# A change to a kernel

A Trainium2 kernel in raw Bass. Each change is traced through the code before it is run; then its result is given, and at the end why.

## The kernel

This version passes the check below. Parts that the changes do not touch are left out, as marked.

~~~python
import numpy as np
from contextlib import ExitStack
import concourse.bass as bass
from concourse import mybir
F32 = mybir.dt.float32
I32 = mybir.dt.int32
I16 = mybir.dt.int16
BF16 = mybir.dt.bfloat16
ALU = mybir.AluOpType
ACT = mybir.ActivationFunctionType
AX = mybir.AxisListType
BIG = 2.0 ** 99
EPS = 1e-5
T = 8
BE = 128 * T
BIAS = 6
W = 42
SL = 4
# ... lines 19 to 27 left out
        self.peel = (self.blocks - 3) % 3
        self.smax = W + self.blocks + -(-(n + 1) // W) + 3 + 3
        assert self.idle + W <= self.nc and self.smax <= 512
class At:
    def __init__(self, i, c):
        self.i, self.c = i, c
    def __add__(self, d):
        return At(self.i, self.c + d)
    def __sub__(self, d):
        return At(self.i, self.c - d)
    @property
    def slot(self):
        return self.c % 3
    def times(self, k, add):
        return self.i * k + (self.c // 3 * k + add)
    def value(self):
        return self.i * 3 + self.c
# ... lines 45 to 48 left out
def build(nc, z, a, ctx):
    B, NCOL, NT, SM = z.blocks, z.nc, z.tiles, z.smax
    N = z.n
    def sb(name, shape, dt=F32):
        return ctx.enter_context(nc.sbuf_tensor(name, shape, dt))
    def pb(name, shape, dt=F32):
        return ctx.enter_context(nc.psum_tensor(name, shape, dt))
    def sem(name):
        return ctx.enter_context(nc.semaphore(name))
    XR = sb("XR", [128, NT, 64])
    WK = sb("WK", [128, NT, 64])
    hT = sb("hT", [65, NCOL])
# ... lines 61 to 72 stand in the diff
    cmat = sb("cmat", [128, W])
    cmb = sb("cmb", [128, W], BF16)
    idb = sb("idb", [128, 128], BF16)
    e0 = sb("e0", [64, 1])
    f0 = sb("f0", [128, 1])
# ... lines 78 to 95 left out
    stg = sb("stg", [128, SL, 4, 192])
    stq = sb("stq", [128, SL, 4, 192], BF16)
    rq = sb("rq", [128, SL, 4, 64])
    Gall = sb("Gall", [128, 3 * T * 128])
    G = [Gall[:, 128 * T * u:128 * T * u + 128 * T].rearrange("p (j c) -> p j c", c=128) for u in range(3)]
# ... lines 101 to 131 left out
    pE = [pb(f"pE{u}", [128, T * 64]) for u in range(3)]
    pY = pb("pY", [128, 512])
    pQ = pb("pQ", [128, 512])
    pS = pb("pS", [128, 512])
    pG = pb("pG", [128, 512])
# ... lines 137 to 142 left out
        return nc.dram_tensor(name, shape, dt, kind="Internal").ap()
    PT = dram("PT", [NCOL, 192], BF16)
    D16 = dram("D16", [B, BE], I16)
    KV = [dram(f"KV{l}", [NCOL, 128]) for l in range(3)]
    QT = [dram(f"QT{l}", [NCOL, 192], BF16) for l in range(3)]
    def place(names):
        return {n: k + 1 for k, n in enumerate(names)}
    def row(v, m):
        return v.rearrange("(a m) -> a m", a=1) if m else v
    s_w = sem("weights_landed")
    s_x = sem("x_landed")
    s_fl = sem("firsts_landed")
    s_dw = sem("dst_landed")
    s_dn = sem("narrow_dst_stored")
    s_o = sem("out_landed")
    su_V, su_P, su_G = sem("setup_V"), sem("setup_P"), sem("setup_G")
# ... lines 159 to 165 left out
                + [f"flg{u}" for u in range(3)] + [f"one{u}" for u in range(3)])
    pSP = place(["t0", "d0", "t1", "d1", "f0", "s0", "s1", "g0", "g1"])
    pSG = place(["ident0", "cmat0", "e00", "ones", "ident", "cmat", "e0", "row", "iota", "hone", "acc"])
    idle = float(z.idle)
    def sync_setup(e):
# ... lines 171 to 190 stand in the diff
    def scalar_setup(e):
        e.dma_start(fl[:, 0, :], a["dst_first"]).then_inc(s_fl, 16)
        e.dma_start(fl[:, 1, :], a["dst_last"]).then_inc(s_fl, 16)
    def pool_setup(e):
        e.memset(ident[:, :], 0.0).then_inc(su_G, 1)
# ... lines 196 to 199 left out
        e.affine_select(out=ident[:, :], in_=ident[:, :], compare_op=ALU.not_equal, fill=1.0,
                        base=0, pattern=[[-1, 128]], channel_multiplier=1).then_inc(su_G, 1)
        e.affine_select(out=cmat[:, :], in_=cmat[:, :], compare_op=ALU.not_equal, fill=1.0,
                        base=-127, pattern=[[128, W]], channel_multiplier=1).then_inc(su_G, 1)
# ... lines 204 to 208 left out
        e.memset(hT[64:65, :], 1.0).then_inc(su_G, 1)
        e.wait_ge(su_G, pSG["hone"])
        e.memset(acc[:, :], 0.0).then_inc(su_G, 1)
    def vector_setup(e):
# ... lines 213 to 216 left out
        e.tensor_copy(idb[:, :], ident[:, :]).then_inc(su_V, 1)
# ... lines 218 to 220 left out
        e.tensor_tensor(wi[:, 0, :], fl[:, 1, :], fl[:, 0, :], ALU.subtract).then_inc(su_V, 1)
# ... lines 222 to 224 left out
        e.tensor_scalar(wi[:, 1, :], wf[:, 0, :], 1.0 / W, None, ALU.mult).then_inc(su_V, 1)
# ... lines 226 to 228 left out
        e.scalar_tensor_tensor(wf[:, 0, :], wf[:, 1, :], -float(W), wf[:, 0, :], ALU.mult, ALU.add).then_inc(su_V, 1)
        e.wait_ge(su_V, pSV["rest"])
        e.tensor_scalar(wf[:, 2, :], wf[:, 0, :], 0.0, None, ALU.is_lt).then_inc(su_V, 1)
        e.tensor_scalar(wf[:, 3, :], wf[:, 0, :], float(W), None, ALU.is_ge).then_inc(su_V, 1)
# ... lines 233 to 237 left out
        e.tensor_tensor(pe_[:, 0, 0:B], wf[:, 1, :], wf[:, 3, :], ALU.add).then_inc(su_V, 1)
        e.wait_ge(su_V, pSV["windows"])
        e.tensor_tensor(pe_[:, 0, 0:B], pe_[:, 0, 0:B], wf[:, 2, :], ALU.subtract).then_inc(su_V, 1)
        e.wait_ge(su_V, pSV["fix"])
        e.tensor_scalar(pe_[:, 0, 0:B], pe_[:, 0, 0:B], 1.0, None, ALU.add).then_inc(su_V, 1)
        e.wait_ge(su_V, pSV["windows1"])
        e.tensor_tensor_scan(pe_[:, 1, 1:B + 1], pe_[:, 3, 0:B], pe_[:, 0, 0:B], 0.0,
                             ALU.mult, ALU.add).then_inc(su_V, 1)
        e.wait_ge(su_V, pSV["scan"])
        e.scalar_tensor_tensor(pe_[:, 2, 0:B], pe_[:, 1, 0:B], -float(W), flf[:, 0, :],
                               ALU.mult, ALU.add).then_inc(su_V, 1)
        e.wait_ge(su_V, pSV["delta"])
        e.tensor_tensor(pe_[:, 0, 0:B - 1], pe_[:, 2, 1:B], pe_[:, 2, 0:B - 1], ALU.subtract).then_inc(su_V, 1)
# ... lines 251 to 253 left out
        e.tensor_copy(pcol[0:HB, :, :], pQ[0:HB, 0:4].rearrange("p (a b) -> p a b", a=2)).then_inc(su_V, 1)
        e.tensor_copy(f0[:, :], pQ[:, 4:5]).then_inc(su_V, 1)
        e.wait_ge(su_V, pSV["pcol"])
        for k in range(2):
            e.tensor_scalar(cmp_[0:HB, k, :], iof[0:HB, :], pcol[0:HB, 0, k:k + 1], None,
                            ALU.is_ge).then_inc(su_V, 1)
            e.tensor_scalar(dlh[0:HB, k, :], ones[0:HB, :], pcol[0:HB, 1, k:k + 1], None,
                            ALU.mult).then_inc(su_V, 1)
        e.wait_ge(su_P, pSP["g1"])
        e.wait_ge(su_V, pSV["f0"])
        e.scalar_tensor_tensor(bf[:, :], iof[:, :], float(W), pG[:, 0:SM], ALU.mult, ALU.add).then_inc(su_V, 1)
        e.wait_ge(su_V, pSV["base"])
        e.tensor_scalar(bf[:, :], bf[:, :], f0[:, 0:1], idle, ALU.add, ALU.min).then_inc(su_V, 1)
        e.tensor_scalar(cmp_[:, 0, :], pS[:, 0:SM], float(B), idle, ALU.is_ge, ALU.mult).then_inc(su_V, 1)
# ... lines 268 to 271 left out
        e.tensor_scalar(tbl[:, 0, :], pS[:, 0:SM], float(B - 1), None, ALU.min).then_inc(su_V, 1)
        e.tensor_scalar(n3[:, 0, :], iof[0:1, :], 3.0, 4.0 + z.peel, ALU.mult, ALU.add).then_inc(su_V, 1)
# ... lines 274 to 276 left out
        e.tensor_reduce(n3[:, 1, 0:1], n3[:, 0, :], AX.X, ALU.add).then_inc(su_V, 1)
# ... lines 278 to 289 left out
        e.tensor_scalar(pmf[:, 1:2], pmf[:, 0:1], float(W), -float(W), ALU.is_ge, ALU.mult).then_inc(su_V, 1)
        e.tensor_scalar(pmf[:, 2:3], pmf[:, 0:1], 2.0 * W, -float(W), ALU.is_ge, ALU.mult).then_inc(su_V, 1)
        e.wait_ge(su_V, pSV["row2"])
        e.tensor_tensor(pmf[:, 3:4], pmf[:, 1:2], pmf[:, 2:3], ALU.add).then_inc(su_V, 1)
        e.wait_ge(su_V, pSV["row12"])
        e.tensor_tensor(pmf[:, 0:1], pmf[:, 0:1], pmf[:, 3:4], ALU.add).then_inc(su_V, 1)
        e.tensor_scalar(cmp_[:, 1, 0:W + 1], iof[:, 0:W + 1], 3.0, None, ALU.mult).then_inc(su_V, 1)
        e.wait_ge(su_V, pSV["thirds"])
        e.tensor_scalar(cmp_[:, 1, 0:W + 1], cmp_[:, 1, 0:W + 1], pmf[:, 4:5], None, ALU.is_le).then_inc(su_V, 1)
        e.wait_ge(su_V, pSV["below"])
        e.tensor_reduce(pmf[:, 4:5], cmp_[:, 1, 0:W + 1], AX.X, ALU.add).then_inc(su_V, 1)
        e.wait_ge(su_V, pSV["third"])
        e.tensor_scalar(bfp[:, :], bf[:, :], pmf[:, 4:5], -1.0, ALU.add, ALU.add).then_inc(su_V, 1)
# ... lines 303 to 309 left out
    def tensor_setup(e):
        e.wait_ge(su_V, pSV["step0"])
        e.wait_ge(su_G, pSG["iota"])
        for k in range(2):
            e.matmul(pQ[0:HB, k:k + 1], pe_[:, 1, 1 + k:B + 1:2], ones[0:1, 0:1],
                     start=True, stop=True).then_inc(su_P, 1)
            e.matmul(pQ[0:HB, 2 + k:3 + k], pe_[:, 0, k:B:2], ones[0:1, 0:1],
                     start=True, stop=True).then_inc(su_P, 1)
        e.matmul(pQ[:, 4:5], ones[0:1, :], flf[:, 0, 0:1], start=True, stop=True).then_inc(su_P, 1)
        e.wait_ge(su_V, pSV["dlh1"])
        for k in range(2):
            e.matmul(pS[:, 0:SM], ones[0:HB, :], cmp_[0:HB, k, :],
                     start=k == 0, stop=k == 1).then_inc(su_P, 1)
        for k in range(2):
            e.matmul(pG[:, 0:SM], dlh[0:HB, k, :], cmp_[0:HB, k, :],
                     start=k == 0, stop=k == 1).then_inc(su_P, 1)
    NG = -(-NT // 4)
# ... lines 327 to 348 stand in the diff
        elif tables:
            rounds = [([c] if c < NG else [], [c - 1] if 1 <= c <= NG else [], [c - 2] if c >= 2 else [])
# ... lines 351 to 388 stand in the diff
            for n, (fo, co, ta) in enumerate(rounds):
                if folds:
                    for c in fo:
                        fold_P(e, c)
                if norm:
# ... lines 394 to 435 stand in the diff
            for n, (fo, co, ta) in enumerate(rounds):
                if norm:
                    for c in co:
                        columns_A(e, c)
                    if fo:
                        ts = slice(4 * fo[0], min(4 * fo[-1] + 4, NT))
# ... lines 442 to 484 stand in the diff
                e.wait_ge(s, v)
            for n, (fo, co, ta) in enumerate(rounds):
                if folds:
                    for c in fo:
# ... lines 489 to 523 stand in the diff
            if folds:
                e.wait_ge(own["V"], pV[end_V, fo[-1]])
            e.tensor_reduce(st[:, 0, ts], XR[:, ts, :], AX.X, ALU.add).then_inc(own["V"], 1)
            e.wait_ge(own["V"], pV["sum", n])
            e.tensor_scalar(st[:, 0, ts], st[:, 0, ts], 1.0 / 64, None, ALU.mult).then_inc(own["V"], 1)
            e.wait_ge(own["V"], pV["mean", n])
            e.tensor_tensor(WK[:, ts, :], XR[:, ts, :], wide[0], ALU.subtract).then_inc(own["V"], 1)
            e.wait_ge(own["V"], pV["cen", n])
            e.tensor_tensor(SQ[:, ts, :], WK[:, ts, :], WK[:, ts, :], ALU.mult).then_inc(own["V"], 1)
            e.wait_ge(own["V"], pV["sq", n])
            e.tensor_reduce(st[:, 1, ts], SQ[:, ts, :], AX.X, ALU.add).then_inc(own["V"], 1)
            e.wait_ge(own["V"], pV["ssq", n])
            e.tensor_scalar(st[:, 1, ts], st[:, 1, ts], 1.0 / 64, EPS, ALU.mult, ALU.add).then_inc(own["V"], 1)
            e.wait_ge(own["A"], pA["std", n])
# ... lines 538 to 557 stand in the diff
        H, C = heads, 64 // heads
        scale = 1.0 / float(np.sqrt(np.float32(C)))
        att = kind == "att"
        AR = 64 + H
        if att:
            order = {
                "V": ["B fhi", "B fm", "B flo", "B cr", "A kj", "A vj", "A prod", "A alpha", "B X", "B Mhi", "B Mm",
                      "B Mlo", "B df", "Z cont", "Z last", "A flag", "Z O", "B d1", "B d", "C facc", "C acc",
                      "A scan", "Z OT", "B vals"],
# ... lines 567 to 569 left out
        else:
            order = {
                "V": ["C acc", "Z O", "Z OT"],
# ... lines 573 to 576 left out
        prog = {k: sem(f"{name}_{k}") for k in "VPA"}
        s_i = [sem(f"{name}_i{u}") for u in range(3)]
        s_e = [sem(f"{name}_e{u}") for u in range(3)]
        s_l = [sem(f"{name}_l{u}") for u in range(3)]
        s_g = [sem(f"{name}_g{u}") for u in range(3)] if att else None
        s_d = None if att else [sem(f"{name}_d{u}") for u in range(3)]
# ... lines 583 to 587 left out
        def val(k, o, s):
            t4 = s + (BIAS - lead[stage[k][o]])
            return t4.times(3 * K[k], 0) + (t4.c % 3) * K[k] + pos[k][o] + 1
        def after(e, k, o, s):
            e.wait_ge(prog[k], val(k, o, s))
        def hold(e):
            e.sem_inc(spare, 1)
        def ge16(e, sems, per, s):
            e.wait_ge(sems[s.slot], s.times(16 * per, 16 * per))
# ... lines 597 to 617 left out
        def v_cont(e, s):
            u, before = s.slot, (s - 1).slot
# ... lines 620 to 761 left out
        def p_Mn(e, s, j):
# ... lines 763 to 768 left out
            lhs = cmb[:, :] if j == T else Ob[u][:, j, :]
# ... lines 770 to 902 left out
        def tensor_step(e, t, on):
            pP = prog["P"]
            zt, at, bt, ct = t + 2, t + 1, t, t - 1
            if not att:
                if "A" in on:
                    p_e0(e, at).then_inc(pP, 1)
                else:
                    missing(e, "P", t, "e", "e")
                if "B" in on:
                    for j in range(T - 1):
                        p_agg(e, bt, j)
                    p_agg(e, bt, T - 1).then_inc(pP, 1)
                else:
                    missing(e, "P", t, "agg7", "agg7")
                if "A" in on:
                    for j in range(T - 1):
                        p_q(e, at, j)
                    p_q(e, at, T - 1).then_inc(pP, 1)
# ... lines 921 to 923 left out
            if "B" in on:
                p_Fb(e, bt).then_inc(pP, 1)
# ... lines 926 to 928 left out
                p_Mn(e, bt, T).then_inc(pP, 1)
            else:
                missing(e, "P", t, "Fb", "Mn")
            if "A" in on:
                for j in range(T - 1):
                    p_q(e, at, j)
                p_q(e, at, T - 1).then_inc(pP, 1)
            else:
                missing(e, "P", t, "q", "q")
            if "C" in on:
# ... lines 939 to 941 left out
                p_agg(e, ct, 3).then_inc(pP, 1)
                for j in range(4, T - 1):
                    p_agg(e, ct, j)
                p_agg(e, ct, T - 1).then_inc(pP, 1)
            else:
                missing(e, "P", t, "agg3", "agg7")
            if "A" in on:
                p_aT(e, at).then_inc(pP, 1)
            else:
                missing(e, "P", t, "aT", "aT")
            if "B" in on:
                for j in range(T - 1):
                    p_Me(e, bt, j)
                p_Me(e, bt, T - 1).then_inc(pP, 1)
            else:
                missing(e, "P", t, "Me", "Me")
            if "Z" in on:
                p_e0(e, zt)
                p_e1(e, zt).then_inc(pP, 1)
            else:
                missing(e, "P", t, "e", "e")
        def scalar_step(e, t, on):
            pA = prog["A"]
            zt, at, bt = t + 2, t + 1, t
            if "A" in on:
                a_tb(e, at).then_inc(pA, 1)
            else:
                missing(e, "A", t, "tb", "tb")
            if "B" in on:
                a_fb(e, bt).then_inc(pA, 1)
                a_fbw(e, bt).then_inc(pA, 1)
            else:
                missing(e, "A", t, "fb", "fbw")
            if "Z" in on:
                a_lb(e, zt).then_inc(pA, 1)
            else:
                missing(e, "A", t, "lb", "lb")
            if "B" in on:
                a_w(e, bt).then_inc(pA, 1)
            else:
                missing(e, "A", t, "w", "w")
            if "Z" in on:
                a_Ob(e, zt).then_inc(pA, 1)
# ... lines 985 to 989 left out
            e.sem_inc(prog["A"], (BIAS - 2) * K["A"])
# ... lines 991 to 1007 left out
        def count_of(e):
            return e.value_load(ntr[0:1, 0:1], min_val=1, max_val=(SM - 3 - z.peel) // 3)
# ... lines 1010 to 1014 left out
            e.sem_inc(prog["V"], (BIAS - 2) * K["V"])
# ... lines 1016 to 1029 left out
        def tensor(e, begin):
            for s, v in begin:
                e.wait_ge(s, v)
            e.sem_inc(prog["P"], (BIAS - 2) * K["P"])
# ... lines 1034 to 1039 left out
            with e.Fori(0, n) as i:
                for c in range(1 + z.peel, 4 + z.peel):
                    tensor_step(e, At(i, c), "ZABC")
            tensor_step(e, At(n, 1 + z.peel), "ABC")
            tensor_step(e, At(n, 2 + z.peel), "BC")
            tensor_step(e, At(n, 3 + z.peel), "C")
            e.wait_ge(prog["P"], val_end("P", n))
            hold(e)
        def scalar(e, begin):
            for s, v in begin:
                e.wait_ge(s, v)
            e.sem_inc(prog["A"], (BIAS - 2) * K["A"])
            n = count_of(e)
# ... lines 1053 to 1055 left out
            for c in range(1, 1 + z.peel):
                scalar_step(e, At(0, c), "ZABC")
            with e.Fori(0, n) as i:
                for c in range(1 + z.peel, 4 + z.peel):
                    scalar_step(e, At(i, c), "ZABC")
            scalar_step(e, At(n, 1 + z.peel), "ABC")
            scalar_step(e, At(n, 2 + z.peel), "BC")
            scalar_step(e, At(n, 3 + z.peel), "C")
            e.wait_ge(prog["A"], val_end("A", n))
            hold(e)
        def block_of(e, s):
            return e.value_load(tbl[0:1, 0, bass.ds(s.value(), 1)], min_val=0, max_val=B - 1)
        def load_ids(e, s, b=None):
            u = s.slot
            b = block_of(e, s) if b is None else b
            if att:
                after(e, "V", "cont", s - 2)
                if not (isinstance(s.i, int) and s.c < 3):
                    hold(e)
                    ge16(e, s_g, T, s - 3)
            else:
                after(e, "V", "O", s - 3)
                hold(e)
            e.dma_start(sdn[u][:, :], a["sdn"][bass.ds(b, 1)].rearrange("a p c -> (a p) c")).then_inc(s_i[u], 16)
        def load_ea(e, s, b):
            u = s.slot
            after(e, "P", "e", s - 3)
            if not att:
                hold(e)
            e.dma_start(ea[u][:, 0:eat.shape[2]], eat[bass.ds(b, 1)].rearrange("a p c -> (a p) c")).then_inc(s_e[u], 16)
        def load_db(e, s, b):
            u = s.slot
# ... lines 1088 to 1100 stand in the diff
            if att:
                for k in range(3):
                    e.dma_start(qw[u][W * k:W * k + W, :],
                                qtab[bass.ds(base, W), 64 * k:64 * k + 64]).then_inc(s_l[u], 16)
            else:
                e.dma_start(qw[u][0:3 * W, :],
                            qtab[bass.ds(base, W), :].rearrange("n (k c) -> (n k) c", k=3)).then_inc(s_l[u], 16)
            if att:
                after(e, "A", "tb", s - 3)
                hold(e)
# ... lines 1111 to 1143 stand in the diff
            hold(e)
            after(e, "V", "vj", s - 3)
            hold(e)
            for j in range(T):
# ... lines 1148 to 1173 stand in the diff
    bfp_V = sem("att_rows_V")
    Mb_V = sem("Mb_ready_V")
    full = N // 128
    stores = len([1 for c0, c1 in parts if min(4 * c1, full) > 4 * c0]) + (1 if N % 128 else 0)
    block = ctx.enter_context(nc.Block())
# ... lines 1179 to 1191 stand in the diff
            if t1 > t0:
                e.dma_start(a["out"][128 * t0:128 * t1, :].rearrange("(t p) c -> p t c", p=128),
                            XR[:, t0:t1, :]).then_inc(s_o, 16)
        if N % 128:
            e.dma_start(a["out"][128 * full:N, :], XR[0:N % 128, full, :]).then_inc(s_o, 16)
        e.wait_ge(s_o, 16 * stores)
# ... lines 1198 to 1207 stand in the diff
        scalar_setup(e)
        first["A"](e, [])
        mean_pass["A"](e, [tables_in, (s_dn, 16)])
        mean_end["A"](e, [])
        for l in range(3):
            att_pass[l]["A"](e, [(Mb_V, l + 1)])
            att_end[l]["A"](e, [])
    @block.vector
    def _(e):
        vector_setup(e)
        e.wait_ge(su_V, len(pSV))
        first["V"](e, [(s_x, 16)])
        mean_pass["V"](e, [(su_G, pSG["acc"]), first["done"]["V"]])
        e.tensor_scalar(bfp[:, :], bf[:, :], pmf[:, 0:1], None, ALU.add).then_inc(bfp_V, 1)
        e.memset(df[:, :], 0.0).then_inc(fold_V, 1)
        mean_end["V"](e, [(fold_V, 1)])
        for l in range(3):
            e.memset(Mb[:, :], BIG).then_inc(Mb_V, 1)
            att_pass[l]["V"](e, [before[l]["done"]["G"], before[l]["done"]["V"], (Mb_V, l + 1), (bfp_V, 1)])
            e.memset(df[:, :], 0.0).then_inc(fold_V, 1)
            att_end[l]["V"](e, [(fold_V, l + 2)])
    @block.tensor
    def _(e):
        tensor_setup(e)
        first["P"](e, [(su_G, pSG["hone"]), (s_w, W_ALL)])
        mean_pass["P"](e, [(s_w, W_ALL), first["done"]["V"], first["done"]["A"], (su_V, len(pSV))])
# ... lines 1234 to 1286 left out
~~~

## The check

Each version is built for the chip and then run in the instruction-level simulator with its race detector on. The run must end, and the outputs must be finite and agree with the reference within bounds. A version can fail by a data race, a semaphore race, a deadlock, NaN or inf, wrong values, a read of memory that it has not written, or a refusal by the build. The simulator fills memory that was never written with NaN and refuses most reads of bytes that still belong to an earlier tile.

## Change 1, to the kernel above

~~~diff
--- before.py
+++ after.py
@@ -61,12 +61,9 @@
     acc = sb("acc", [66, NCOL])
     SQ = sb("SQ", [128, NT, 64])
     st = sb("st", [128, 4, NT])
-    w1 = sb("w1", [65, 64])
-    wr = sb("wr", [65, 64])
     bd16 = sb("bd16", [128, T * 64])
-    wkvq = sb("wkvq", [65, 3, 192])
+    wn = sb("wn", [65, 4, 256])
     bd32 = sb("bd32", [128, 3, 256])
-    wskip = sb("wskip", [65, 3, 64])
     pra = sb("pra", [128, 1])
     dn = sb("dn", [128, 2, 4, 2])
     ident = sb("ident", [128, 128])
@@ -171,20 +168,18 @@
         e.dma_start(dwide, a["dr"].rearrange("b j p -> (b j p)").rearrange("(p c) -> p c", p=128)).then_inc(s_dw, 16)
         e.dma_start(XR[:, :, :], a["x"].rearrange("(t p) c -> p t c", p=128)).then_inc(s_x, 16)
         e.wait_ge(su_V, pSV["bd32"])
-        e.dma_start(w1[0:64, :], a["W1"][0:64, :]).then_inc(s_w, 16)
-        e.dma_start(w1[64:65, :], row(a["b1"], 1)).then_inc(s_w, 16)
-        e.dma_start(wr[0:64, :], a["Wres"]).then_inc(s_w, 16)
-        e.dma_start(wr[64:65, :], row(a["bres"], 1)).then_inc(s_w, 16)
+        e.dma_start(wn[0:64, 0, 128:192], a["W1"][0:64, :]).then_inc(s_w, 16)
+        e.dma_start(wn[64:65, 0, 128:192], row(a["b1"], 1)).then_inc(s_w, 16)
+        e.dma_start(wn[0:64, 0, 192:256], a["Wres"]).then_inc(s_w, 16)
+        e.dma_start(wn[64:65, 0, 192:256], row(a["bres"], 1)).then_inc(s_w, 16)
         for j in range(T):
             e.dma_start(bd16[16 * j:16 * j + 16, 64 * j:64 * j + 64], a["W1"][64:80, :]).then_inc(s_w, 16)
         for l in range(3):
-            for m, c in enumerate("kvq"):
-                e.dma_start(wkvq[0:64, l, 64 * m:64 * m + 64], a[f"W{c}{l}"]).then_inc(s_w, 16)
-                e.dma_start(wkvq[64:65, l, 64 * m:64 * m + 64], row(a[f"b{c}{l}"], 1)).then_inc(s_w, 16)
+            for m, c in enumerate("kvqs"):
+                e.dma_start(wn[0:64, l + 1, 64 * m:64 * m + 64], a[f"W{c}{l}"]).then_inc(s_w, 16)
+                e.dma_start(wn[64:65, l + 1, 64 * m:64 * m + 64], row(a[f"b{c}{l}"], 1)).then_inc(s_w, 16)
             for j in range(4):
                 e.dma_start(bd32[32 * j:32 * j + 32, l, 64 * j:64 * j + 64], a[f"We{l}"]).then_inc(s_w, 16)
-            e.dma_start(wskip[0:64, l, :], a[f"Ws{l}"]).then_inc(s_w, 16)
-            e.dma_start(wskip[64:65, l, :], row(a[f"bs{l}"], 1)).then_inc(s_w, 16)
         e.wait_ge(su_V, pSV["narrow"])
         e.dma_start(D16.rearrange("b m -> (b m)").rearrange("(p c) -> p c", p=128), dnarrow).then_inc(s_dn, 16)
         e.dma_start(pra[:, :], a["prelu"].rearrange("(a m) -> a m", a=1).to_broadcast([128, 1])).then_inc(s_w, 16)
@@ -327,22 +322,25 @@
     tiles_of = [min(4, NT - 4 * c) for c in range(NG)]
     PART = 4
     parts = [(c, min(c + PART, NG)) for c in range(0, NG, PART)]
-    s_t = [sem(f"tables_landed{k}") for k in range(SL)]
-    stored = [0] * SL
-    def node_phase(name, kind, l, H, weights, lhs_n, kv, qt):
+    s_kv = [sem(f"kv_landed{k}") for k in range(SL)]
+    s_qt = [sem(f"q_landed{k}") for k in range(SL)]
+    kv_stored, qt_stored = [0] * SL, [0] * SL
+    def node_phase(name, kind, w, H, kv, qt):
         own = {k: sem(f"{name}_{k}") for k in "VPAG"}
         norm = kind in ("first", "mean")
         folds = kind != "first"
         tables = kind != "last"
         rows = 64 + H
         func = ACT.Relu if norm else ACT.Copy
-        per = (1 if kv is None else 2) * 16
-        landed = [{}, list(stored)]
-        if tables:
-            for c in range(NG):
-                landed[0][c] = landed[1][c % SL]
-                landed[1][c % SL] += per
-            stored[:] = landed[1]
+        kv_landed, qt_landed = list(kv_stored), list(qt_stored)
+        before_kv, before_qt = {}, {}
+        for c in range(NG if tables else 0):
+            before_qt[c] = qt_landed[c % SL]
+            qt_landed[c % SL] += 16
+            if kv is not None:
+                before_kv[c] = kv_landed[c % SL]
+                kv_landed[c % SL] += 16
+        kv_stored[:], qt_stored[:] = kv_landed, qt_landed
         if norm:
             rounds = [(range(*parts[n]) if n < len(parts) else (), range(*parts[n - 1]) if n else (),
                        range(*parts[n - 1]) if n else ()) for n in range(len(parts) + 1)]
@@ -351,38 +349,51 @@
                       for c in range(NG + 2)]
         else:
             rounds = [(range(*p), (), ()) for p in parts]
+        late = range(NG) if kv is not None else ()
         fold_V = ["den", "rcp", "avg", "val"] + {"mid": ["neg", "act"]}.get(kind, ["xr"])
         end_V = fold_V[-1]
         norm_V = ["sum", "mean", "cen", "sq", "ssq", "var", "rstd", "nrm"]
+        col_bank = (pE[2], pY)
+        kv_bank = (pE[0], pE[1])
+        q_bank = (pQ, pE[0] if kv is None else pE[2])
+        q_P, q_A, q_V = ["qs"], ["qf", "sk", "hi"], ["rr", "mi", "lo"]
         oV, oP, oA, oG = [], [], [], []
         for n, (fo, co, ta) in enumerate(rounds):
             if folds:
                 oG += [("clr", c) for c in fo]
                 for c in fo:
-                    oP += [("ftr", c, j) for j in range(tiles_of[c])] + [("fmm", c, j) for j in range(tiles_of[c])]
+                    oP += [("ftr", c)]
                     oV += [(o, c) for o in fold_V]
             if norm:
                 for c in co:
-                    oP += [("tr", c, j) for j in range(tiles_of[c])]
+                    oP += [("tr", c)]
                     oA += [("col", c)]
                 if fo:
                     oV += [(o, n) for o in norm_V]
                     oA += [("std", n)]
             for c in ta:
-                oP += [("mm", c, j) for j in range(tiles_of[c])]
-                oA += [("ev", c, h) for h in range(0, tiles_of[c], 2)] + [("hi", c)]
-                oV += [(o, c) for o in ("rr", "mi", "lo")]
+                if kv is not None:
+                    oP += [("mm", c)]
+                    oA += [("ev", c)]
+                else:
+                    oP += [(o, c) for o in q_P]
+                    oA += [(o, c) for o in q_A]
+                    oV += [(o, c) for o in q_V]
             if tables and not norm:
                 for c in co:
-                    oP += [("tr", c, j) for j in range(tiles_of[c])]
+                    oP += [("tr", c)]
                     oA += [("col", c)]
+        for c in late:
+            oP += [(o, c) for o in q_P]
+            oA += [(o, c) for o in q_A]
+            oV += [(o, c) for o in q_V]
         pV, pP, pA, pG_ = place(oV), place(oP), place(oA), place(oG)
-        def end_P(what, c):
-            return pP[what, c, tiles_of[c] - 1]
         def round_of(c):
             return next(n for n, r in enumerate(rounds) if c in r[0])
         def cells(c):
             return slice(4 * c, 4 * c + tiles_of[c])
+        def cover(c, j):
+            return slice(512 * c + 128 * j, 512 * c + 128 * j + 128)
         def tensor(e, ready):
             for s, v in ready:
                 e.wait_ge(s, v)
@@ -394,42 +405,48 @@
                     for c in co:
                         columns_P(e, c)
                 for c in ta:
-                    rows_P(e, c)
+                    if kv is not None:
+                        rows_P(e, c)
+                    else:
+                        query_P(e, c)
                 if tables and not norm:
                     for c in co:
                         columns_P(e, c)
+            for c in late:
+                query_P(e, c)
         def fold_P(e, c):
-            u = c % 2
-            ra, rb = (pS, pG)[u], (pQ, pY)[u]
-            lhs = wr[:, :] if kind == "mean" else wskip[:, l, :]
+            ra = (pS, pG)[c % 2]
             if c >= 2:
-                e.wait_ge(own["V"], pV["val", c - 2])
+                e.wait_ge(own["V"], pV["avg", c - 2])
             for j in range(tiles_of[c]):
-                cols = slice(512 * c + 128 * j, 512 * c + 128 * j + 128)
-                e.transpose(ra[:, rows * j:rows * j + rows], acc[0:rows, cols],
-                            ident[0:rows, 0:rows]).then_inc(own["P"], 1)
-            for j in range(tiles_of[c]):
-                cols = slice(512 * c + 128 * j, 512 * c + 128 * j + 128)
-                e.matmul(rb[:, 64 * j:64 * j + 64], hT[:, cols], lhs, start=True, stop=True).then_inc(own["P"], 1)
+                p = e.transpose(ra[:, rows * j:rows * j + rows], acc[0:rows, cover(c, j)], ident[0:rows, 0:rows])
+            p.then_inc(own["P"], 1)
         def columns_P(e, c):
             if norm:
                 e.wait_ge(own["V"], pV["nrm", round_of(c)])
             else:
                 e.wait_ge(own["V"], pV[end_V, c])
-            if c:
-                e.wait_ge(own["A"], pA["col", c - 1])
+            if c >= 2:
+                e.wait_ge(own["A"], pA["col", c - 2])
             for j in range(tiles_of[c]):
-                e.transpose(pE[2][0:64, 128 * j:128 * j + 128], WK[:, 4 * c + j, :],
-                            ident[:, :]).then_inc(own["P"], 1)
+                p = e.transpose(col_bank[c % 2][0:64, 128 * j:128 * j + 128], WK[:, 4 * c + j, :], ident[:, :])
+            p.then_inc(own["P"], 1)
         def rows_P(e, c):
             e.wait_ge(own["A"], pA["col", c])
-            for h in range(0, tiles_of[c], 2):
-                if c:
-                    e.wait_ge(own["A"], pA["ev", c - 1, h])
-                for j in range(min(2, tiles_of[c] - h)):
-                    e.matmul(pE[h // 2][:, lhs_n * j:lhs_n * j + lhs_n],
-                             hT[:, 512 * c + 128 * (h + j):512 * c + 128 * (h + j) + 128],
-                             weights, start=True, stop=True).then_inc(own["P"], 1)
+            if c >= 2:
+                e.wait_ge(own["A"], pA["ev", c - 2])
+            for j in range(tiles_of[c]):
+                p = e.matmul(kv_bank[c % 2][:, 128 * j:128 * j + 128], hT[:, cover(c, j)], wn[:, w, 0:128],
+                             start=True, stop=True)
+            p.then_inc(own["P"], 1)
+        def query_P(e, c):
+            e.wait_ge(own["A"], pA["col", c])
+            if c >= 2:
+                e.wait_ge(own["A"], pA["sk", c - 2])
+            for j in range(tiles_of[c]):
+                p = e.matmul(q_bank[c % 2][:, 128 * j:128 * j + 128], hT[:, cover(c, j)], wn[:, w, 128:256],
+                             start=True, stop=True)
+            p.then_inc(own["P"], 1)
         def scalar(e, ready):
             for s, v in ready:
                 e.wait_ge(s, v)
@@ -442,43 +459,51 @@
                         e.wait_ge(own["V"], pV["var", n])
                         e.activation(st[:, 2, ts], st[:, 1, ts], ACT.Sqrt).then_inc(own["A"], 1)
                 for c in ta:
-                    rows_A(e, c)
+                    if kv is not None:
+                        rows_A(e, c)
+                    else:
+                        query_A(e, c)
                 if tables and not norm:
                     for c in co:
                         columns_A(e, c)
+            for c in late:
+                query_A(e, c)
         def columns_A(e, c):
-            e.wait_ge(own["P"], end_P("tr", c))
+            e.wait_ge(own["P"], pP["tr", c])
             e.activation(hT[0:64, 512 * c:512 * c + 128 * tiles_of[c]],
-                         pE[2][0:64, 0:128 * tiles_of[c]], func).then_inc(own["A"], 1)
+                         col_bank[c % 2][0:64, 0:128 * tiles_of[c]], func).then_inc(own["A"], 1)
         def rows_A(e, c):
-            g = c % SL
-            if landed[0][c]:
-                e.wait_ge(s_t[g], landed[0][c])
+            g, m = c % SL, tiles_of[c]
+            if before_kv[c]:
+                e.wait_ge(s_kv[g], before_kv[c])
+            e.wait_ge(own["P"], pP["mm", c])
+            e.activation(stg[:, g, 0:m, 0:128], kv_bank[c % 2][:, 0:128 * m].rearrange("p (t c) -> p t c", t=m),
+                         ACT.Copy).then_inc(own["A"], 1)
+        def query_A(e, c):
+            g, m = c % SL, tiles_of[c]
+            both = q_bank[c % 2][:, 0:128 * m].rearrange("p (t c) -> p t c", t=m)
             if c >= SL:
                 e.wait_ge(own["V"], pV["lo", c - SL])
-            for h in range(0, tiles_of[c], 2):
-                m = min(2, tiles_of[c] - h)
-                e.wait_ge(own["P"], pP["mm", c, h + m - 1])
-                e.activation(stg[:, g, h:h + m, 0:lhs_n],
-                             pE[h // 2][:, 0:lhs_n * m].rearrange("p (t c) -> p t c", t=m),
-                             ACT.Copy).then_inc(own["A"], 1)
-            e.wait_ge(own["A"], pA["hi", c] - 1)
-            e.activation(stq[:, g, 0:tiles_of[c], 0:64], stg[:, g, 0:tiles_of[c], lhs_n - 64:lhs_n],
-                         ACT.Copy).then_inc(own["A"], 1)
+            e.wait_ge(own["P"], pP["qs", c])
+            e.activation(stg[:, g, 0:m, 128:192], both[:, :, 0:64], ACT.Copy).then_inc(own["A"], 1)
+            e.activation(SQ[:, cells(c), :], both[:, :, 64:128], ACT.Copy).then_inc(own["A"], 1)
+            if before_qt[c]:
+                e.wait_ge(s_qt[g], before_qt[c])
+            e.wait_ge(own["A"], pA["qf", c])
+            e.activation(stq[:, g, 0:m, 0:64], stg[:, g, 0:m, 128:192], ACT.Copy).then_inc(own["A"], 1)
         def sync(e):
+            if kv is not None:
+                for c in range(NG):
+                    e.wait_ge(own["A"], pA["ev", c])
+                    e.dma_start(kv[512 * c:512 * c + 128 * tiles_of[c], :].rearrange("(t p) c -> p t c", p=128),
+                                stg[:, c % SL, 0:tiles_of[c], 0:128]).then_inc(s_kv[c % SL], 16)
             for c in range(NG):
-                g = c % SL
-                cover = slice(512 * c, 512 * c + 128 * tiles_of[c])
-                if kv is not None:
-                    e.wait_ge(own["A"], pA["hi", c] - 1)
-                    e.dma_start(kv[cover, :].rearrange("(t p) c -> p t c", p=128),
-                                stg[:, g, 0:tiles_of[c], 0:128]).then_inc(s_t[g], 16)
                 e.wait_ge(own["V"], pV["lo", c])
-                e.dma_start(qt[cover, :].rearrange("(t p) c -> p t c", p=128),
-                            stq[:, g, 0:tiles_of[c], :]).then_inc(s_t[g], 16)
+                e.dma_start(qt[512 * c:512 * c + 128 * tiles_of[c], :].rearrange("(t p) c -> p t c", p=128),
+                            stq[:, c % SL, 0:tiles_of[c], :]).then_inc(s_qt[c % SL], 16)
         def pool(e):
             for c in range(NG):
-                e.wait_ge(own["P"], end_P("ftr", c))
+                e.wait_ge(own["P"], pP["ftr", c])
                 e.memset(acc[:, 512 * c:512 * c + 128 * tiles_of[c]], 0.0).then_inc(own["G"], 1)
         def vector(e, ready):
             for s, v in ready:
@@ -489,35 +514,36 @@
                         fold_V_ops(e, c)
                 if norm and fo:
                     norm_V_ops(e, n, fo)
-                for c in ta:
-                    rows_V(e, c)
+                if kv is None:
+                    for c in ta:
+                        query_V(e, c)
+            for c in late:
+                query_V(e, c)
         def fold_V_ops(e, c):
             m, u = tiles_of[c], c % 2
-            ra, rb = (pS, pG)[u], (pQ, pY)[u]
-            pr = ra[:, 0:rows * m].rearrange("p (t c) -> p t c", c=rows)
+            pr = (pS, pG)[u][:, 0:rows * m].rearrange("p (t c) -> p t c", c=rows)
             den = dn[:, u, 0:m, 0:H]
-            val, tmp, xr = WK[:, cells(c), :], SQ[:, cells(c), :], XR[:, cells(c), :]
-            skip = rb[:, 0:64 * m].rearrange("p (t c) -> p t c", c=64)
-            e.wait_ge(own["P"], end_P("fmm", c))
+            val, skip, xr = WK[:, cells(c), :], SQ[:, cells(c), :], XR[:, cells(c), :]
+            e.wait_ge(own["P"], pP["ftr", c])
             e.tensor_scalar(den, pr[:, :, 64:64 + H], 1.0 if kind == "mean" else 1e-16, None,
                             ALU.max if kind == "mean" else ALU.add).then_inc(own["V"], 1)
             e.wait_ge(own["V"], pV["den", c])
             e.reciprocal(den, den).then_inc(own["V"], 1)
             e.wait_ge(own["V"], pV["rcp", c])
             e.tensor_tensor(
-                tmp.rearrange("p t (h c) -> p t h c", h=H), pr[:, :, 0:64].rearrange("p t (h c) -> p t h c", h=H),
+                val.rearrange("p t (h c) -> p t h c", h=H), pr[:, :, 0:64].rearrange("p t (h c) -> p t h c", h=H),
                 den.unsqueeze(3).to_broadcast([128, m, H, 64 // H]), ALU.mult).then_inc(own["V"], 1)
             e.wait_ge(own["V"], pV["avg", c])
-            e.tensor_tensor(val, tmp, skip, ALU.add).then_inc(own["V"], 1)
+            e.tensor_tensor(val, val, skip, ALU.add).then_inc(own["V"], 1)
             e.wait_ge(own["V"], pV["val", c])
             if kind == "mean":
                 e.scalar_tensor_tensor(xr, val, 0.0, xr, ALU.max, ALU.add).then_inc(own["V"], 1)
             elif kind == "last":
                 e.tensor_tensor(xr, xr, val, ALU.add).then_inc(own["V"], 1)
             else:
-                e.tensor_scalar(tmp, val, 0.0, pra[:, 0:1], ALU.min, ALU.mult).then_inc(own["V"], 1)
+                e.tensor_scalar(skip, val, 0.0, pra[:, 0:1], ALU.min, ALU.mult).then_inc(own["V"], 1)
                 e.wait_ge(own["V"], pV["neg", c])
-                e.scalar_tensor_tensor(val, val, 0.0, tmp, ALU.max, ALU.add).then_inc(own["V"], 1)
+                e.scalar_tensor_tensor(val, val, 0.0, skip, ALU.max, ALU.add).then_inc(own["V"], 1)
         def norm_V_ops(e, n, fo):
             ts = slice(4 * fo[0], min(4 * fo[-1] + 4, NT))
             wide = [st[:, k, ts].unsqueeze(2).to_broadcast([128, ts.stop - ts.start, 64]) for k in range(4)]
@@ -538,20 +564,20 @@
             e.reciprocal(st[:, 3, ts], st[:, 2, ts]).then_inc(own["V"], 1)
             e.wait_ge(own["V"], pV["rstd", n])
             e.tensor_tensor(WK[:, ts, :], WK[:, ts, :], wide[3], ALU.mult).then_inc(own["V"], 1)
-        def rows_V(e, c):
+        def query_V(e, c):
             g, m4 = c % SL, tiles_of[c]
-            src = stg[:, g, 0:m4, lhs_n - 64:lhs_n]
             hi, lo, mi = (stq[:, g, 0:m4, 64 * k:64 * k + 64] for k in range(3))
             rr = rq[:, g, 0:m4, :]
             e.wait_ge(own["A"], pA["hi", c])
-            e.tensor_tensor(rr, src, hi, ALU.subtract).then_inc(own["V"], 1)
+            e.tensor_tensor(rr, stg[:, g, 0:m4, 128:192], hi, ALU.subtract).then_inc(own["V"], 1)
             e.wait_ge(own["V"], pV["rr", c])
             e.tensor_copy(mi, rr).then_inc(own["V"], 1)
             e.wait_ge(own["V"], pV["mi", c])
             e.tensor_tensor(lo, rr, mi, ALU.subtract).then_inc(own["V"], 1)
         done = {k: (own[k], len(o)) for k, o in zip("VPAG", (oV, oP, oA, oG))}
         part_end = [pV[end_V, c1 - 1] if folds else 0 for c0, c1 in parts]
-        return dict(V=vector, P=tensor, A=scalar, G=pool, S=sync, done=done, tables=list(zip(s_t, stored)),
+        return dict(V=vector, P=tensor, A=scalar, G=pool, S=sync, done=done,
+                    kv_tables=list(zip(s_kv, kv_stored)), q_tables=list(zip(s_qt, qt_stored)),
                     parts=[(own["V"], v) for v in part_end])
     spare = sem("spare")
     def edge_pass(name, kind, l, heads, qtab, kvtab, eat):
@@ -1088,13 +1114,9 @@
             after(e, "V", "OT", s - 3)
             hold(e)
             e.dma_start(db[u][:, :], D16[bass.ds(b, 1), :].to_broadcast([128, T * 128])).then_inc((s_l if att else s_d)[u], 16)
-        def load_rest(e, s, b, edges=True):
-            u = s.slot
-            if edges:
-                load_ea(e, s, b)
+        def load_rows(e, s, b):
+            u = s.slot
             base = e.value_load(tbl[0:1, 1, bass.ds(s.value(), 1)], min_val=0, max_val=z.idle)
-            if att:
-                load_db(e, s, b)
             after(e, "P", "q", s - 3)
             if not att:
                 hold(e)
@@ -1111,33 +1133,53 @@
                 for h in range(2):
                     e.dma_start(dr[u][T * h:T * h + T, :],
                                 a["dr"][bass.ds(b, 1)].rearrange("a p c -> (a p) c")).then_inc(s_l[u], 16)
-        def every(e, begin, ready, f, do):
+        first_blocks = {}
+        def sync_edges(e, begin):
+            for s, v in begin:
+                e.wait_ge(s, v)
+            for c in range(3):
+                first_blocks[c] = block_of(e, At(0, c))
+            if att:
+                for c in range(3):
+                    load_ids(e, At(0, c), first_blocks[c])
+                for c in range(3):
+                    load_ea(e, At(0, c), first_blocks[c])
+                    load_db(e, At(0, c), first_blocks[c])
+            else:
+                for c in range(3):
+                    load_ea(e, At(0, c), first_blocks[c])
+        def sync_step(e, s):
+            b = block_of(e, s)
+            if att:
+                load_ids(e, s, b)
+                load_ea(e, s, b)
+                load_db(e, s, b)
+            else:
+                load_ea(e, s, b)
+            load_rows(e, s, b)
+        def sync(e, ready):
+            n = count_of(e)
+            for s, v in ready:
+                e.wait_ge(s, v)
+            for c in range(3):
+                load_rows(e, At(0, c), first_blocks[c])
+            for c in range(3, 3 + z.peel):
+                sync_step(e, At(0, c))
+            with e.Fori(0, n) as i:
+                for c in range(3 + z.peel, 6 + z.peel):
+                    sync_step(e, At(i, c))
+        def pool_step(e, s):
+            b = block_of(e, s)
+            load_ids(e, s, b)
+        def pool_ids(e, begin, ready):
             for s, v in begin:
                 e.wait_ge(s, v)
             n = count_of(e)
-            first = [block_of(e, At(0, c)) for c in range(3)]
-            for c in range(3):
-                f(e, At(0, c), first[c])
-            for s, v in ready:
-                e.wait_ge(s, v)
-            for c in range(3):
-                do(At(0, c), first[c], False)
-            for c in range(3, 3 + z.peel):
-                do(At(0, c), block_of(e, At(0, c)), True)
+            for c in range(3 + z.peel):
+                pool_step(e, At(0, c))
             with e.Fori(0, n) as i:
                 for c in range(3 + z.peel, 6 + z.peel):
-                    do(At(i, c), block_of(e, At(i, c)), True)
-        def sync(e, begin, ready):
-            def do(s, b, ids):
-                if ids and att:
-                    load_ids(e, s, b)
-                load_rest(e, s, b, ids or att)
-            every(e, begin, ready, load_ids if att else load_ea, do)
-        def pool_ids(e, begin, ready):
-            def do(s, b, ids):
-                if ids:
-                    load_ids(e, s, b)
-            every(e, begin, [], load_ids, do)
+                    pool_step(e, At(i, c))
         def gathers(e, s):
             u = s.slot
             ge16(e, s_i, 1, s)
@@ -1148,26 +1190,26 @@
                 e.indirect_dma_start(G[u][:, j, :], None, kvtab,
                                      bass.IndirectOffsetOnAxis(ap=sdn[u][:, j:j + 1], axis=0)).then_inc(s_g[u], 16)
         def pool(e, begin, ready):
+            n = count_of(e)
             for s, v in ready:
                 e.wait_ge(s, v)
-            n = count_of(e)
             for c in range(3 + z.peel):
                 gathers(e, At(0, c))
             with e.Fori(0, n) as i:
                 for c in range(3 + z.peel, 6 + z.peel):
                     gathers(e, At(i, c))
-        return dict(V=vector, P=tensor, A=scalar if att else scalar_mean, S=sync, G=pool if att else pool_ids)
-    first = node_phase("first", "first", 0, 1, w1[:, :], 64, None, PT)
+        return dict(V=vector, P=tensor, A=scalar if att else scalar_mean, S=sync, E=sync_edges, G=pool if att else pool_ids)
+    first = node_phase("first", "first", 0, 1, None, PT)
     mean_pass = edge_pass("m", "mean", 0, 1, PT, None, a["ea16"])
-    mean_end = node_phase("mean_end", "mean", 0, 1, wkvq[:, 0, :], 192, KV[0], QT[0])
+    mean_end = node_phase("mean_end", "mean", 1, 1, KV[0], QT[0])
     att_pass, att_end = [], []
     for l in range(3):
         H = 2 if l < 2 else 1
         att_pass.append(edge_pass(f"a{l}", "att", l, H, QT[l], KV[l], a["ea32"]))
         if l < 2:
-            att_end.append(node_phase(f"end{l}", "mid", l, H, wkvq[:, l + 1, :], 192, KV[l + 1], QT[l + 1]))
+            att_end.append(node_phase(f"end{l}", "mid", l + 2, H, KV[l + 1], QT[l + 1]))
         else:
-            att_end.append(node_phase("end2", "last", 2, H, None, 0, None, None))
+            att_end.append(node_phase("end2", "last", 0, H, None, None))
     before = [mean_end, att_end[0], att_end[1]]
     tables_in = (su_V, pSV["ntr"])
     fold_V = sem("fold_ready_V")
@@ -1179,13 +1221,13 @@
     @block.sync
     def _(e):
         sync_setup(e)
+        mean_pass["E"](e, [tables_in])
         first["S"](e)
-        mean_pass["S"](e, [tables_in], first["tables"] + [tables_in, (s_dn, 16)])
-        mean_end["S"](e)
+        mean_pass["S"](e, first["q_tables"] + [(s_dn, 16)])
         for l in range(3):
-            att_pass[l]["S"](e, [(fold_V, l + 1)], before[l]["tables"] + [tables_in])
-            if l < 2:
-                att_end[l]["S"](e)
+            att_pass[l]["E"](e, [(fold_V, l + 1), (s_dn, 16)])
+            before[l]["S"](e)
+            att_pass[l]["S"](e, before[l]["q_tables"])
         for (c0, c1), (s, v) in zip(parts, att_end[2]["parts"]):
             t0, t1 = 4 * c0, min(4 * c1, full)
             e.wait_ge(s, v)
@@ -1198,10 +1240,10 @@
     @block.gpsimd
     def _(e):
         pool_setup(e)
-        mean_pass["G"](e, [tables_in], first["tables"] + [tables_in, (s_dn, 16)])
+        mean_pass["G"](e, [tables_in], [(s_dn, 16)])
         mean_end["G"](e)
         for l in range(3):
-            att_pass[l]["G"](e, [], before[l]["tables"] + [tables_in])
+            att_pass[l]["G"](e, [], before[l]["kv_tables"] + [tables_in])
             att_end[l]["G"](e)
     @block.scalar
     def _(e):
~~~

### Trace

1. The hunks, in order.
- Weights: `w1`, `wr`, `wkvq`, `wskip` become `wn [65,4,256]`, and the `s_w` DMAs are retargeted.
- Node phase setup: `s_t` splits into `s_kv` and `s_qt` (4 slots each), counts `before_kv` and `before_qt`, `late` queries, bank pairs `col_bank`, `kv_bank`, `q_bank`, and fewer increments on P.
- Tensor side: the fold matmul is gone. `rows_P` does k|v, `query_P` does q|skip.
- Scalar side: `rows_A` fills `stg[...,0:128]`. `query_A` fills `stg[...,128:192]`, `SQ` (skip) and `stq`.
- Sync side: kv stores, then q stores, on separate semaphores.
- Vector side: skip is read from `SQ`, the average goes straight to `WK`, and `query_V` replaces `rows_V`.
- Edge pass: `load_rest` splits into `load_ea`/`load_db` and `load_rows`. `every` becomes `sync_edges` (E), `sync` (S) and `pool_ids`.
- Block bodies: on sync, E now stands before the node phase's S. Pool begins and ready lists change.

2. Weights. The old DMA count on `s_w` is 4 + 8 + 3·(6+4+2) + 1 = 49. The new one is 4 + 8 + 3·(8+4) + 1 = 49, so W_ALL can stay. `wn[:,0,128:256]` holds W1|Wres with biases in row 64; `wn[:,l+1,:]` holds k,v,q,s. Is `wn[:,0,0:128]`, never written, ever read? Only `rows_P` reads columns 0:128, and it runs with w = 1, 2, 3, since `first` has kv None. Per partition the growth is 4096 − (256+256+2304+768) = 512 bytes.

3. Does each skip meet its own layer? `first` (w=0) puts h·Wres in `SQ` for `mean_end`. `mean_end` (w=1) puts h·Ws0 for `att_end[0]`, and w=2, 3 serve the next two. The former code multiplied the same hT by the same weights one phase later, so the values agree.

4. Can `SQ` be overwritten too early? In `mean_end`, fold reads `skip`, then the norm writes `SQ[:, ts, :]` in the same V stream; `val` was waited on through `xr` (`pV[end_V, fo[-1]]`). `query_A(c)` writes `SQ` after `pP["qs", c]`, which follows `pA["col", c]`, `pP["tr", c]` and `pV["nrm", round]`, so the squares have been consumed. In "mid", tr waits on `pV[end_V, c]`, after `act` read the temporary. V sees the skip of the former phase because `query_V` waited on `pA["hi", c]`, numbered after `sk`.

5. Banks. Each holds 4·128 fp32 = 2 KiB, exactly one bank. `q_bank[1]` and `col_bank[0]` are both pE[2] in kv phases. Could the late query c=1 hit pE[2] while a later column block is still read there? P has by then passed `rows_P(NG-1)`, which waited on `pA["col", NG-1]`; all column reads are complete. pE[0] and pE[1] reuse waits on `ev` c−2, pQ on `sk` c−2, pS/pG on `avg` c−2, the last reader of `pr`. One increment on the last matmul of a group is sound, because the Trainium skill's page "TensorE: Matmul & The Clock Gate" says matmuls complete in program order. Several `start=True` groups share a bank at disjoint columns and none accumulates further, so cleared bits do no harm.

6. Staging. `stg[:, g, :, 0:128]` for c ≥ 4 waits on `s_kv[g]` ≥ `before_kv[c]`. The next DMA on that slot is issued only after its own `ev`, hence one in flight per semaphore. `s_qt` behaves likewise through `hi` and `lo`. So in `first`: `before_qt[0..3]` = 0 and `before_qt[4]` = 16. `query_A(4)` blocks until the store of c = 0 has landed.

7. Who issues that store? `first["S"]`, on sync, whose body now reads `mean_pass["E"](e, [tables_in])` and only then `first["S"](e)`. Does E block on anything that follows from the stores? It runs the mean branch: `load_ea(e, At(0, c), first_blocks[c])`, whose first line is `after(e, "P", "e", s - 3)`.

8. The value for c = 0: s−3 = At(0,−3). `val` adds BIAS − lead. The lead table is left out, but "e" in the mean pass is issued by `p_e0(e, at)` with `at = t + 1`, giving lead 1 and At(0, 2). Then val = 0·3K + (2//3)·3K + 2K + pos + 1 = 2K + pos + 1, with K = K["P"]. That is greater than zero. For c = 1: At(0,3), value 3K + pos + 1. For c = 2: At(0,4), value 4K + pos + 1, which needs even the first tensor step. Any plausible lead still leaves pos + 1 ≥ 1.

9. Who raises `prog["P"]` of the mean pass? Its tensor stream: `for s, v in begin: e.wait_ge(s, v)`, then `e.sem_inc(prog["P"], (BIAS - 2) * K["P"])`, i.e. 4K. The begin list is `[(s_w, W_ALL), first["done"]["V"], first["done"]["A"], (su_V, len(pSV))]`. So the bump comes only after every instruction of `first` on A and V has counted, `hi` of c = 4 and `lo` of c = 4 among them.

10. The circle: sync waits in `load_ea(At(0,0))` for P's bump; P waits for `first["done"]["A"]`; A waits in `query_A(4)` at `e.wait_ge(s_qt[0], 16)`; that increment is the store for c = 0, behind sync's wait. Before the change `first["S"](e)` stood ahead of `mean_pass["S"]`, so the stores flowed while A worked. No other engine issues the stores.

11. The circle needs NG ≥ 5. Is N that large? The sizes are left out. With NG ≤ 4 the staging slots would never be reused within a phase, and `parts`, in fours of groups, would hold one entry. The setup also splits the B blocks into halves of HB partitions (`pe_[:, 1, 1 + k:B + 1:2]`), which is useful only for B above 128, over 131,000 edge slots; `smax <= 512` leaves room for about 10,000 nodes. With 10,000 nodes NT is 79 and NG is 20. Small N looks unlikely, though no printed line states it.

12. Same question for attention: `att_pass[l]["E"]` precedes `before[l]["S"]`. `load_ids` waits `after(e, "V", "cont", s - 2)`, raised only by V's pass, which begins after `before[l]["done"]["V"]`. That needs `lo` of every c, hence A's `rows_A(4)` waiting on `s_kv[0]`, a store again behind E. The same circle, met later.

13. Remaining places. Pool gathers wait on `kv_tables`, and the q rows on `q_tables` plus `s_dn`; `load_db` reads D16 after `(s_dn, 16)` in E's begin. The mean pass's pool ids no longer wait on the tables and read only `a["sdn"]` under `tables_in`. `load_rows` keeps its q wait. No race shows here ahead of the circle.

14. Weighing. The numerics, banks and buffers hold. The order of sync's body closes a wait cycle during `first`, certain on every schedule once NG exceeds SL = 4, and met before any edge pass runs. The only doubt is the unprinted node count. The forecast is a hang: sync on the mean pass's P count, tensor on A's finish, scalar on `s_qt[0]`.

Verdict before the run: it deadlocks (chance of passing: 9 in 100).

### Result

The version deadlocked.

~~~text
DeadlockException: Deadlock detected!
simulate(): machine quiescent with 33 timeline(s) still parked — deadlock:
  core 0 I-135: parked on SemWait { wait: SyncWait { sync_type: semaphore, id: 123, ant_name: Some("m_P"), wait_mode: sem_ge_imm, wait_value: Some(7), wait_reg: None }, receive_overhead_ns: 0 }
  core 0 I-2206: parked on SemWait { wait: SyncWait { sync_type: semaphore, id: 122, ant_name: Some("m_V"), wait_mode: sem_ge_imm, wait_value: Some(5), wait_reg: None }, receive_overhead_ns: 8 }
  core 0 I-3191: parked on SemWait { wait: SyncWait { sync_type: semaphore, id: 113, ant_name: Some("q_landed0"), wait_mode: sem_ge_imm, wait_value: Some(16), wait_reg: None }, receive_overhead_ns: 4 }
  core 0 I-4914: parked on SemWait { wait: SyncWait { sync_type: semaphore, id: 120, ant_name: Some("first_A"), wait_mode: sem_ge_imm, wait_value: Some(26), wait_reg: None }, receive_overhead_ns: 7 }
[cut]
~~~

## Trying a fix

Steps 7 to 10 and 12 found this. `m_P` 7 is sync's `load_ea(At(0,0))`; `q_landed0` 16 is scalar's `query_A(4)`. With NG at least 9, `first_A` 26 is `hi` of c = 4, vector's wait. `m_V` 5 is likely pool's first `load_ids`; the rest is cut. Both E calls must follow their stores.

~~~diff
--- before.py
+++ after.py
@@ -1222,10 +1222,10 @@
     def _(e):
         sync_setup(e)
+        first["S"](e)
         mean_pass["E"](e, [tables_in])
-        first["S"](e)
         mean_pass["S"](e, first["q_tables"] + [(s_dn, 16)])
         for l in range(3):
+            before[l]["S"](e)
             att_pass[l]["E"](e, [(fold_V, l + 1), (s_dn, 16)])
-            before[l]["S"](e)
             att_pass[l]["S"](e, before[l]["q_tables"])
         for (c0, c1), (s, v) in zip(parts, att_end[2]["parts"]):
~~~

The stores now depend only on their own phase's A and V counts, so `query_A(4)` gets its 16 and the pass can raise its counters before E waits on them. E still precedes the wait for `q_tables`, and the packed weights, banks and split semaphores stay. No memory or count is added. The remaining risk is a fault in the bank sharing, `SQ` reuse or shortened ready lists that the early deadlock hid; the printed code shows none. Chance of passing: 84 in 100.

The patched version passed the check.

The pass confirms that the stores of `first` no longer stand behind a wait that needs them; the patched version was not run on a chip. It cures the circle, and the attention hunk was not tested alone. "Both E calls must follow their stores" holds only while E's waits stay as they are. The phrase "before E waits on them" says too much: sync may reach E's wait before P raises the count, and what matters is that no store of that phase stands behind the wait. Given up is issuing the first edge loads ahead of the stores; E still precedes the wait for `q_tables`. Reading `m_V` as pool's rests on a left-out lead.

## Why change 1 failed

The rule comes from the code: a wait must not precede, on its own queue, an instruction that the producer of the awaited count needs. The same `after` line stands in the passing kernel; there `first["S"](e)` preceded `mean_pass["S"]`, and the patched version restores that order while keeping E as a separate part. The circle lies in program order, so a chip would hang too (not run).

The trace in hindsight. The forecast was right; steps 7 to 10 decided it.

Step 13 is false where it says "the mean pass's pool ids no longer wait on the tables". The old `pool_ids` called `every(e, begin, [], load_ids, do)` and dropped its ready list, so they never did.

Step 14's "tensor on A's finish" is false as the parking place. P stops inside `first`, in `query_P(7)`, waiting for `sk` of c = 5, count 28, while A stands at 25. Step 10's "P waits for `first["done"]["A"]`" holds as what the bump needs, not as the place where P stops.

Step 1 is false where it says that pool's begins change: the begin lists of the pool calls are `[tables_in]` and `[]` on both sides, and only the ready lists differ.

Step 8 inferred the lead; the printed 7 agrees with it. Step 11 guessed the node count. The message settles NG above 4, and 26 needs a third `std` ahead of `hi` of c = 4, hence NG of at least 9.

Step 12's later circle was not reached in the failing run. The patched version lacks it, because `before[l]["S"]` now stands ahead of `att_pass[l]["E"]`.

To carry over. When prefetch loads are moved ahead of stores on one queue, evaluate each wait of the prefetch at its first trip, and check whether the engine that raises that semaphore first needs, itself or through another engine, one of the stores now behind it.
